# A change to a kernel

A Trainium2 kernel in raw Bass. Each change is traced through the code before it is run; then its result is given, and at the end why.

## The inputs

From the reference program:

~~~python
kernel_name = 'mk_macaron_d1_jaxref_r8_4f3afa'
~~~

The reference program's inputs, by name, type and shape:

~~~text
L0_attn_hidden_states: float32 [4, 256, 512]
L0_attn_Wq: float32 [512, 4096]
L0_attn_Wk: float32 [512, 1024]
L0_attn_Wv: float32 [512, 1024]
L0_attn_Wo: float32 [4096, 512]
L0_ffn_W: float32 [512, 512]
L0_ffn_lora_A: float32 [32, 512]
L0_ffn_lora_B: float32 [512, 32]
L0_ffn_magnitude: float32 [512]
~~~

## The kernel

This version passes the check below. Parts that the changes do not touch are left out, as marked.

~~~python
from contextlib import ExitStack
import concourse.bass as bass
from concourse import mybir
P = 128
B, N, HID = 4, 256, 512
H, KVH, D, W = 32, 8, 128, 64
R = 32
GRP = H // KVH
HEADS = GRP + 1
KT = HID // P
TOK = B * N // P
TT = N // P
NB = N // W
QW = GRP * D
UNITS = KVH * B
EPS = 1e-5
GATE_NORM = 16.0
MOST = 85.0 * GATE_NORM
FAR = -1.0e30
BIG = 3.0e38
F32 = mybir.dt.float32
F32R = mybir.dt.float32r
BF16 = mybir.dt.bfloat16
ALU = mybir.AluOpType
ACT = mybir.ActivationFunctionType
AX_X = mybir.AxisListType.X
KEYS = 5
DQ = KEYS * P
DSTEP = DQ + N
LIN_KEYS = (0, 1, 3, 4)
STATE_KEYS = 2
C_COS, C_SIN, C_WIN, C_LIN, C_ID, C_ONE = 0, TT * D, 2 * TT * D, 2 * TT * D + 3 * P, 2 * TT * D + 5 * P, 2 * TT * D + 6 * P
C_ALL = C_ONE + N
SPLIT_AT = ((0,), (1,), (2, 3), ())
WIN_OF_BLOCK = (0, 1, 2, 1)
def layer_program(nc, hs, wq, wk, wv, wo, fw, la, lb, mag, consts, out):
    ctx = ExitStack()
    with ctx:
        def sb(name, shape, dt=F32):
            return ctx.enter_context(nc.sbuf_tensor(name, shape, dt))
        def sem(name):
            return ctx.enter_context(nc.semaphore(name))
        def sems(name, n=2):
            return [sem(f"{name}{i}") for i in range(n)]
# ... lines 45 to 66 left out
        G = sb("G", [P, N])
# ... lines 68 to 74 left out
        mix = sb("mix", [P, 8, P])
        mT = sb("mT", [P, 8, P])
        o_bf = sb("o_bf", [P, TT, GRP, P], BF16)
        o_r = sb("o_r", [P, TT, GRP, P], F32R)
# ... lines 79 to 94 left out
        eff = wo_raw
        ff_hi = [w_hi[i][:, :, 0:HID] for i in (1, 0)]
        ff_lo = [w_lo[i][:, :, 0:HID] for i in (1, 0)]
        lbT = mT[0:R, 0:4, :].rearrange("p a b -> p (a b)")
        la_sb = mT[0:R, 4:8, :].rearrange("p a b -> p (a b)")
        lb_sb = k2[:, :].rearrange("p (c r) -> p c r", r=R)
        cos = cst[:, C_COS:C_SIN].rearrange("p (t d) -> p t d", d=D)
        sin = cst[:, C_SIN:C_WIN].rearrange("p (t d) -> p t d", d=D)
        win = cst[:, C_WIN:C_LIN].rearrange("p (n k) -> p n k", k=P)
        lin = cst[:, C_LIN:C_ID].rearrange("p (n k) -> p n k", k=P)
        ident = cst[:, C_ID:C_ONE]
        ones = cst[:, C_ONE:C_ALL]
        bank = [ctx.enter_context(nc.psum_tensor(f"bank{i}", [P, 512], F32)) for i in range(8)]
        q_bank, kv_bank = bank[0], bank[1]
        norm_bank = ((bank[0], bank[2]), (bank[1], bank[3]))
        turn_bank = bank[2:4]
        score_bank = bank[4:6]
        lin_bank = bank[6:8]
        x_in = sems("x_in", TOK)
        cst_in, fw_in, lora_in = sem("cst_in"), sem("fw_in"), sem("lora_in")
        lb_turned, lb_copied, ba_made, eff_made = sem("lb_turned"), sem("lb_copied"), sem("ba_made"), sem("eff_made")
        squared, rooted, scaled_c, eff_scaled = sem("squared"), sem("rooted"), sem("scaled_c"), sem("eff_scaled")
        fwt_turned, fwt_copied = sem("fwt_turned"), sem("fwt_copied")
        fw_hi_ready, fw_lo_ready = sem("fw_hi_ready"), sem("fw_lo_ready")
        stats_made, aggregated, eps_added = sems("stats_made", 3), sems("aggregated", 3), sems("eps_added", 3)
        dev_made, rstd_made, xn_made = sems("dev_made", 3), sems("rstd_made", 3), sems("xn_made", 3)
        xn_turned, xt_hi_made, xt_lo_made = sems("xn_turned", 3), sems("xt_hi_made", 3), sems("xt_lo_made", 3)
        ffn_made, ffn_added, stored = sem("ffn_made"), sem("ffn_added"), sem("stored")
        w_in = sems("w_in")
# ... lines 124 to 131 left out
        kraw_turned, kr_turned, ks_turned = sem("kraw_turned"), sem("kr_turned"), sem("ks_turned")
        kraw_copied, kr_copied, ks_copied = sem("kraw_copied"), sem("kr_copied"), sem("ks_copied")
        qr_turned, qr_copied, es_turned = sems("qr_turned"), sems("qr_copied"), sems("es_turned")
        abs_made, kexp_made, kln_made = sem("abs_made"), sem("kexp_made"), sem("kln_made")
# ... lines 136 to 141 left out
        lin_made, lin_masked, mixed = sems("lin_made"), sems("lin_masked"), sems("mixed")
        m_turned, m_copied, pv_made, o_copied, o_ready = (
            sems("m_turned"), sems("m_copied"), sems("pv_made"), sems("o_copied"), sems("o_ready"))
        out_made, out_added = sems("out_made"), sems("out_added")
        def over_units(eng, step):
            for b in range(B):
                step(0, b, first=b == 0, last=False)
            with eng.Fori(1, KVH - 1, 2) as g:
                for b in range(B):
                    step(g, b, first=False, last=False, odd=True)
                for b in range(B):
                    step(g + 1, b, first=False, last=False)
            for b in range(B):
                step(KVH - 1, b, first=False, last=b == B - 1, odd=True, last_group=True)
        block = ctx.enter_context(nc.Block())
        @block.sync
        def _(sp):
            sp.dma_start(cst[:, :], consts).then_inc(cst_in, 16)
            sp.dma_start(lb_sb, lb.rearrange("(c p) r -> p c r", p=P)).then_inc(lora_in, 16)
            sp.dma_start(la_sb, la).then_inc(lora_in, 16)
            sp.dma_start(fwt[:, :, :], fw.rearrange("(c p) i -> p c i", p=P)).then_inc(fw_in, 16)
            sp.dma_start(magc[:, :], mag).then_inc(fw_in, 16)
            for i in range(TOK):
                sp.dma_start(x[:, i, :], hs[i * P:(i + 1) * P, :]).then_inc(x_in[i], 16)
            def load_chunk(g, k):
                s = k % 2
                rows = slice(k * P, (k + 1) * P)
                sp.dma_start(w_raw[s][:, 0:QW], wq[rows, bass.ds(g * QW, QW)]).then_inc(w_in[s], 16)
                sp.dma_start(w_raw[s][:, QW:QW + D], wk[rows, bass.ds(g * D, D)]).then_inc(w_in[s], 16)
                sp.dma_start(w_raw[s][:, QW + D:], wv[rows, bass.ds(g * D, D)]).then_inc(w_in[s], 16)
            for k in range(KT):
                if k >= 2:
                    sp.wait_ge(w_hi_ready, k - 1)
                    sp.wait_ge(w_lo_ready, k - 1)
                load_chunk(0, k)
            sp.wait_ge(fwt_turned, KT)
            sp.dma_start(wo_raw[:, :, :], wo[0:QW, :].rearrange("(h d) n -> d h n", d=D)).then_inc(wo_in, 16)
            with sp.Fori(1, KVH) as g:
                for k in range(KT):
                    sp.wait_ge(w_hi_ready, g * KT + (k - 1))
                    sp.wait_ge(w_lo_ready, g * KT + (k - 1))
                    load_chunk(g, k)
                    if k == KT - 1:
                        sp.wait_ge(wo_hi_ready, g)
                        sp.wait_ge(wo_lo_ready, g)
                        sp.dma_start(wo_raw[:, :, :], wo[bass.ds(g * QW, QW), :].rearrange("(h d) n -> d h n", d=D))\
                          .then_inc(wo_in, 16)
            for i in range(TOK):
                sp.wait_ge(ffn_added, TOK + i + 1)
                sp.dma_start(out[i * P:(i + 1) * P, :], x[:, i, :]).then_inc(stored, 16)
            sp.wait_ge(stored, 16 * TOK)
        @block.tensor
        def _(pe):
            def three(dst, a_hi, a_lo, b_hi, b_lo, start, stop):
                pe.matmul(dst, a_hi, b_hi, start=start, stop=False)
                pe.matmul(dst, a_hi, b_lo, start=False, stop=False)
                return pe.matmul(dst, a_lo, b_hi, start=False, stop=stop)
            def turn_norm(r, i):
                pe.wait_ge(xn_made[r], i + 1)
                if i >= 2:
                    pe.wait_ge(xt_lo_made[r], i - 1)
                for k in range(KT):
                    t = pe.transpose(norm_bank[r % 2][i % 2][:, k * P:(k + 1) * P], xn[r % 2][i % 2][:, k * P:(k + 1) * P],
                                     ident)
                t.then_inc(xn_turned[r], 1)
            def ffn(f):
                i, second = f % TOK, f // TOK
                pe.wait_ge(xt_hi_made[2 * second], i + 1)
                pe.wait_ge(xt_lo_made[2 * second], i + 1)
                if i >= 2:
                    pe.wait_ge(ffn_added, f - 1)
                for k in range(KT):
                    if i == 0:
                        pe.wait_ge(fw_hi_ready, second * KT + k + 1)
                        pe.wait_ge(fw_lo_ready, second * KT + k + 1)
                    cols = slice(i * P, (i + 1) * P)
                    mm = three(score_bank[f % 2][:, :], xt_hi[:, k, cols], xt_lo[:, k, cols],
                               ff_hi[second][:, k, :], ff_lo[second][:, k, :], k == 0, k == KT - 1)
                mm.then_inc(ffn_made, 1)
            pe.wait_ge(cst_in, 16)
            pe.wait_ge(lora_in, 32)
            for c in range(KT):
                t = pe.transpose(bank[0][0:R, c * P:(c + 1) * P], lb_sb[:, c, :], ident)
            t.then_inc(lb_turned, 1)
            pe.wait_ge(lb_copied, 1)
            for c in range(KT):
                pe.matmul(bank[4 + c][:, :], lbT[:, c * P:(c + 1) * P], la_sb, start=True, stop=True).then_inc(ba_made, 1)
            for c in range(KT):
                pe.wait_ge(eff_scaled, c + 1)
                for k in range(KT):
                    t = pe.transpose(bank[k][:, c * P:(c + 1) * P], eff[:, c, k * P:(k + 1) * P], ident)
                t.then_inc(fwt_turned, 1)
            pe.wait_ge(fwt_copied, KT)
            for i in range(TOK + 4):
                if i < TOK:
                    turn_norm(0, i)
                if 0 <= i - 4 < TOK:
                    turn_norm(1, i - 4)
                if 0 <= i - 1 < TOK:
                    ffn(i - 1)
            def project(u, b, tile, wpar, new_weights, first=False):
                if new_weights is not None:
                    pe.wait_ge(w_hi_ready, new_weights)
                    pe.wait_ge(w_lo_ready, new_weights)
                i = b * TT + tile
                cols = slice(i * P, (i + 1) * P)
                if first and tile == 0:
                    for r in range(2):
                        pe.wait_ge(xt_hi_made[r], TOK)
                        pe.wait_ge(xt_lo_made[r], TOK)
                elif tile == 0:
                    pe.wait_ge(kraw_copied, u)
                else:
                    pe.wait_ge(q_copied[0], u + 1)
                for k in range(KT):
                    mm = three(q_bank[:, :], xt_hi[:, k, cols], xt_lo[:, k, cols],
                               w_hi[wpar][:, k, 0:QW], w_lo[wpar][:, k, 0:QW], k == 0, k == KT - 1)
                mm.then_inc(q_made[tile], 1)
                if tile == 0 and not first:
                    pe.wait_ge(kr_copied, u)
                if tile == 1 and not first:
                    pe.wait_ge(ks_copied, u)
                if tile == 1 and first:
                    pe.wait_ge(kv_copied[0], u + 1)
                for k in range(KT):
                    mm = three(kv_bank[:, 0:2 * D], xt_hi[:, k, cols], xt_lo[:, k, cols],
                               w_hi[wpar][:, k, QW:], w_lo[wpar][:, k, QW:], k == 0, k == KT - 1)
                mm.then_inc(kv_made[tile], 1)
            def output(u, b, wo_count, between=None):
                if b == 0:
                    pe.wait_ge(wo_hi_ready, wo_count)
                    pe.wait_ge(wo_lo_ready, wo_count)
                for tile in range(TT):
                    pe.wait_ge(o_ready[tile], u + 1)
                    for h in range(GRP):
                        pe.matmul(score_bank[tile][:, :], o_r[:, tile, h, :], wo_hi[:, h, :], start=h == 0, stop=False)
                        mm = pe.matmul(score_bank[tile][:, :], o_r[:, tile, h, :], wo_lo[:, h, :], start=False,
                                       stop=h == GRP - 1)
                    mm.then_inc(out_made[tile], 1)
                    if tile == 0 and between:
                        between()
            project(0, 0, 0, 0, KT, first=True)
            project(0, 0, 1, 0, None, first=True)
            def step(g, b, first, last, odd=False, last_group=False):
                u = g * B + b
                par = int(odd)
                nb, npar = (b + 1, par) if b + 1 < B else (0, 1 - par)
                vu = v[b % 2]
                pe.wait_ge(kv_copied[0], u + 1)
                pe.wait_ge(kv_copied[1], u + 1)
                for tile in range(TT):
                    t = pe.transpose(q_bank[:, tile * P:(tile + 1) * P], qk[tile][:, GRP, :], ident)
                t.then_inc(kraw_turned, 1)
                pe.wait_ge(roped[0], u + 1)
                pe.wait_ge(roped[1], u + 1)
                for tile in range(TT):
                    t = pe.transpose(kv_bank[:, tile * P:(tile + 1) * P], rc[tile][:, GRP, :], ident)
                t.then_inc(kr_turned, 1)
                for tile in range(TT):
                    if not first:
                        pe.wait_ge(m_copied[tile], u)
                    for h in range(GRP):
                        t = pe.transpose(turn_bank[tile][:, h * P:(h + 1) * P], rc[tile][:, h, :], ident)
                    t.then_inc(qr_turned[tile], 1)
                if not last:
                    project(u + 1, nb, 0, npar, (g + 2) * KT if b == B - 1 else None)
                for half in range(2):
                    pe.wait_ge(qr_copied[half], u + 1)
                    if not (isinstance(u, int) and u < 2):
                        pe.wait_ge(out_added[half], u - 1)
                    for n in (2 * half, 2 * half + 1):
                        for hp in range(2):
                            r = (n * 2 + hp) % 4
                            q = qrT[:, n, 2 * hp:2 * hp + 2, :].rearrange("p h t -> p (h t)")
                            if n == 2:
                                pe.matmul(score_bank[1][:, r * P:r * P + W], q, krT[:, 2 * W:3 * W], start=True, stop=True)
                                mm = pe.matmul(score_bank[1][:, r * P + W:(r + 1) * P], q, krT[:, W:2 * W],
                                               start=True, stop=True)
                            else:
                                mm = pe.matmul(score_bank[half][:, r * P:(r + 1) * P], q, krT[:, half * P:(half + 1) * P],
                                               start=True, stop=True)
                    mm.then_inc(scored[half], 1)
                for tile in range(TT):
# ... lines 325 to 328 left out
                if last:
                    pe.wait_ge(kr_copied, u + 1)
                else:
                    pe.wait_ge(kv_copied[0], u + 2)
                for tile in range(TT):
                    t = pe.transpose(kv_bank[:, tile * P:(tile + 1) * P], es[tile][:, GRP, :], ident)
                t.then_inc(ks_turned, 1)
                if not last:
                    project(u + 1, nb, 1, npar, None)
                pe.wait_ge(kg_made, u + 1)
                for half in range(2):
# ... lines 340 to 342 left out
                    for n in (2 * half, 2 * half + 1):
                        for hp in range(2):
                            r = (n * 2 + hp) % 4
                            mm = pe.matmul(lin_bank[half][:, r * P:(r + 1) * P],
                                           qg[:, n, 2 * hp:2 * hp + 2, :].rearrange("p h t -> p (h t)"),
                                           kg[:, LIN_KEYS[n], :], start=True, stop=True)
                    mm.then_inc(lin_made[half], 1)
                pe.transpose(turn_bank[0][:, 0:P], kg[:, STATE_KEYS, :], ident).then_inc(k2_turned, 1)
                def make_state():
                    pe.wait_ge(k2_copied, u + 1)
                    pe.matmul(turn_bank[1][:, 0:D], k2[:, :], vu[:, 0, :], start=True, stop=True).then_inc(state_made, 1)
                pe.wait_ge(masked[0], u + 1)
                pe.wait_ge(masked[1], u + 1)
                if first:
                    make_state()
                else:
                    pb = (b - 1) % B
                    output(u - 1, pb, g + 1 if pb == 0 else None, make_state)
                pe.wait_ge(state_copied, u + 1)
                for half in range(2):
                    pe.wait_ge(mixed[half], u + 1)
                    for r in range(4):
                        t = pe.transpose(turn_bank[half][:, r * P:(r + 1) * P], mix[:, 4 * half + r, :], ident)
                    t.then_inc(m_turned[half], 1)
                pe.wait_ge(m_copied[0], u + 1)
                pe.matmul(lin_bank[0][:, :], vu[:, 0, :], mT[:, 0:4, :], start=True, stop=True).then_inc(pv_made[0], 1)
                for n, half_cols in ((2, slice(0, 2 * P)), (3, slice(2 * P, 4 * P))):
                    pe.matmul(lin_bank[1][:, half_cols], state[:, n - 2, :],
                              qg[:, n, :, :], start=n == 2, stop=False, skip_group_check=True)
                pe.wait_ge(m_copied[1], u + 1)
                pe.wait_ge(v_mixed, u + 1)
                pe.matmul(lin_bank[1][:, 0:2 * P], vmix[:, :], mT[:, 4:6, :], start=False, stop=False, skip_group_check=True)
                pe.matmul(lin_bank[1][:, 2 * P:4 * P], vu[:, 1, :], mT[:, 6:8, :], start=False, stop=True,
                          skip_group_check=True).then_inc(pv_made[1], 1)
            over_units(pe, step)
            for tile in range(TT):
                pe.wait_ge(out_added[tile], UNITS - 1)
            output(UNITS - 1, B - 1, None)
            pe.wait_ge(m_copied[0], UNITS)
            pe.wait_ge(ks_copied, UNITS)
            pe.wait_ge(kraw_copied, UNITS)
            for i in range(TOK + 1):
                if i < TOK:
                    turn_norm(2, i)
                if i == 1:
                    for tile in range(TT):
                        pe.wait_ge(out_added[tile], UNITS)
                if i >= 1:
                    ffn(TOK + i - 1)
        @block.scalar
        def _(act):
            def root(r, i, n=1):
                act.wait_ge(eps_added[r], i + n)
                act.activation(dev[:, i:i + n], meanvar[:, i:i + n, 1], ACT.Sqrt).then_inc(dev_made[r], n)
            def copy_norm(r, i):
                act.wait_ge(xn_turned[r], i + 1)
                if r == 1:
                    act.wait_ge(ffn_made, i + 1)
                act.activation(xt_hi[:, :, i * P:(i + 1) * P],
                               norm_bank[r % 2][i % 2][:, :].rearrange("p (k t) -> p k t", k=KT),
                               ACT.Copy).then_inc(xt_hi_made[r], 1)
            def split_chunk(g, k, par):
                act.wait_ge(w_in[k % 2], (g * 2 + (k // 2 + 1)) * 48)
                act.activation(w_hi[par][:, k, :], w_raw[k % 2][:, :], ACT.Copy).then_inc(w_hi_ready, 1)
            act.wait_ge(lb_turned, 1)
            act.activation(lbT, bank[0][0:R, :], ACT.Copy).then_inc(lb_copied, 1)
            root(0, 0, TOK)
            for c in range(KT):
                act.wait_ge(eff_made, c + 1)
                if c >= 2:
                    act.wait_ge(squared, c - 1)
                act.activation(squares[c % 2], eff[:, c, :], ACT.Square, accum_out=norm2[:, c:c + 1]).then_inc(squared, 1)
            act.wait_ge(squared, KT)
            act.activation(colscale[:, :], norm2[:, :], ACT.Sqrt).then_inc(rooted, 1)
            for k in range(KT):
                if k < 2:
                    split_chunk(0, k, 0)
            act.wait_ge(fwt_turned, KT)
            for k in range(KT):
                act.activation(ff_hi[0][:, k, :], bank[k][:, :], ACT.Copy).then_inc(fw_hi_ready, 1)
            for k in range(KT):
                act.wait_ge(fw_lo_ready, k + 1)
                act.activation(fwt[:, k, :], bank[k][:, :], ACT.Copy).then_inc(fwt_copied, 1)
            for i in range(TOK + 4):
                if i < TOK:
                    copy_norm(0, i)
                if 0 <= i - 2 < TOK:
                    root(1, i - 2)
                if i in (1, 2):
                    split_chunk(0, i + 1, 0)
                if 0 <= i - 4 < TOK:
                    copy_norm(1, i - 4)
            def split_wo(g, first=False):
                act.wait_ge(wo_in, (g + 1) * 16)
                if not first:
                    act.wait_ge(out_made[1], g * B)
                act.activation(wo_hi[:, :, :], wo_raw[:, :, :], ACT.Copy).then_inc(wo_hi_ready, 1)
            def copy_projected(u, upar, tile, first=False):
                act.wait_ge(q_made[tile], u + 1)
                if not first:
                    act.wait_ge(rotated[tile], u)
                    act.wait_ge(es_made[tile], u)
                act.activation(qk[tile][:, 0:GRP, :].rearrange("p h d -> p (h d)"), q_bank[:, :], ACT.Copy)\
                   .then_inc(q_copied[tile], 1)
                act.wait_ge(kv_made[tile], u + 1)
                if not first:
                    act.wait_ge(kraw_turned, u)
                act.activation(qk[tile][:, GRP, :], kv_bank[:, 0:D], ACT.Copy)
                if not (isinstance(u, int) and u < 2):
                    act.wait_ge(pv_made[1], u - 1)
                    act.wait_ge(v_mixed, u - 1)
                act.activation(v[upar][:, tile, :], kv_bank[:, D:2 * D], ACT.Copy).then_inc(kv_copied[tile], 1)
            def exp_projected(u, tile, first=False):
                act.wait_ge(max_made[tile], u + 1)
                act.wait_ge(q_copied[tile], u + 1)
                act.wait_ge(kv_copied[tile], u + 1)
                if not first:
                    act.wait_ge(es_turned[tile], u)
                    act.wait_ge(ks_turned, u)
                    act.wait_ge(es_recip[tile], u)
                for h in range(HEADS):
                    a = act.activation(es[tile][:, h, :], qk[tile][:, h, :], ACT.Exp, bias=nmax[tile][:, h:h + 1],
                                       accum_out=esum[tile][:, h:h + 1])
                a.then_inc(es_made[tile], 1)
            act.preload_act_table_set("natural_log_exp_and_others")
            for tile in range(TT):
                copy_projected(0, 0, tile, first=True)
                exp_projected(0, tile, first=True)
            def step(g, b, first, last, odd=False, last_group=False):
                u = g * B + b
                par = int(odd)
                act.wait_ge(kraw_turned, u + 1)
                if not first:
                    act.wait_ge(logs_made, u)
                act.activation(krawT[:, :], q_bank[:, 0:N], ACT.Copy).then_inc(kraw_copied, 1)
                act.wait_ge(kr_turned, u + 1)
                if not first:
                    act.wait_ge(scored[1], u)
                act.activation(krT[:, :], kv_bank[:, 0:N], ACT.Copy).then_inc(kr_copied, 1)
                act.wait_ge(abs_made, u + 1)
                act.activation(lnk[:, :], lnk[:, :], ACT.Exp).then_inc(kexp_made, 1)
                for tile in range(TT):
# ... lines 485 to 498 left out
                if not first:
                    act.wait_ge(kg_made, u)
                act.activation(ksT[:, :], kv_bank[:, 0:N], ACT.Copy).then_inc(ks_copied, 1)
                if not last:
                    exp_projected(u + 1, 0)
# ... lines 504 to 520 left out
                if not first:
                    act.wait_ge(pv_made[1], u)
                act.activation(state[:, 0, :], turn_bank[1][:, 0:D], ACT.Copy)
                act.activation(state[:, 1, :], turn_bank[1][:, 0:D], ACT.Copy, scale=dec[:, DSTEP:DSTEP + 1])\
                   .then_inc(state_copied, 1)
                for half in range(2):
                    act.wait_ge(m_turned[half], u + 1)
                    if not first:
                        act.wait_ge(pv_made[half], u)
                    act.activation(mT[:, 4 * half:4 * half + 4, :].rearrange("p r q -> p (r q)"), turn_bank[half][:, :],
                                   ACT.Copy).then_inc(m_copied[half], 1)
                if not last:
                    exp_projected(u + 1, 1)
                if b == 0:
                    split_wo(g, first=first)
                if last_group:
                    act.activation(ff_hi[1][:, b, :], fwt[:, b, :], ACT.Copy).then_inc(fw_hi_ready, 1)
                for half in range(2):
                    act.wait_ge(pv_made[half], u + 1)
                    if not first:
                        act.wait_ge(o_ready[half], u)
                    act.activation(o_bf[:, half, :, :].rearrange("p h (n t) -> p h n t", n=2),
                                   lin_bank[half][:, :].rearrange("p (n h t) -> p h n t", n=2, h=GRP),
                                   ACT.Copy, scale=0.5).then_inc(o_copied[half], 1)
            over_units(act, step)
            for i in range(TOK + 3):
                if i < TOK:
                    root(2, i)
                if 0 <= i - 2 < TOK:
                    copy_norm(2, i - 2)
        @block.vector
        def _(dve):
            def statistics(r, i):
                if r == 0:
                    dve.wait_ge(x_in[i], 16)
                elif r == 1:
                    dve.wait_ge(ffn_added, i + 1)
                elif i >= TOK - TT:
                    dve.wait_ge(out_added[i % TT], UNITS)
                dve.bn_stats(stat[:, i, :], x[:, i, :]).then_inc(stats_made[r], 1)
                dve.wait_ge(stats_made[r], i + 1)
                if r >= 1:
                    dve.wait_ge(xn_made[r - 1], i + 1)
                dve.bn_aggr(meanvar[:, i, :], stat[:, i, :]).then_inc(aggregated[r], 1)
                dve.wait_ge(aggregated[r], i + 1)
                dve.tensor_scalar(meanvar[:, i, 1:2], meanvar[:, i, 1:2], EPS, None, ALU.add).then_inc(eps_added[r], 1)
            def invert_dev(r, i, n=1):
                dve.wait_ge(dev_made[r], i + n)
                dve.reciprocal(rstd[:, i:i + n], dev[:, i:i + n]).then_inc(rstd_made[r], n)
            def normalise(r, i):
                dve.wait_ge(rstd_made[r], i + 1)
                if i >= 2:
                    dve.wait_ge(xn_turned[r], i - 1)
                dve.tensor_scalar(xn[r % 2][i % 2], x[:, i, :], meanvar[:, i, 0:1], rstd[:, i:i + 1],
                                  ALU.subtract, ALU.mult).then_inc(xn_made[r], 1)
            def rest_norm(r, i):
                cols = slice(i * P, (i + 1) * P)
                dve.wait_ge(xt_hi_made[r], i + 1)
                dve.tensor_tensor(xt_lo[:, :, cols], norm_bank[r % 2][i % 2][:, :].rearrange("p (k t) -> p k t", k=KT),
                                  xt_hi[:, :, cols].bitcast(F32), ALU.subtract).then_inc(xt_lo_made[r], 1)
            def add_ffn(f):
                dve.wait_ge(ffn_made, f + 1)
                dve.tensor_tensor(x[:, f % TOK, :], score_bank[f % 2][:, :], x[:, f % TOK, :], ALU.add)\
                   .then_inc(ffn_added, 1)
            for i in range(TOK // 2):
                statistics(0, i)
            dve.wait_ge(fw_in, 32)
            for c in range(KT):
                dve.wait_ge(ba_made, c + 1)
                dve.tensor_tensor(eff[:, c, :], bank[4 + c][:, :], fwt[:, c, :], ALU.add).then_inc(eff_made, 1)
                statistics(0, TOK // 2 + c)
            invert_dev(0, 0, TOK)
            dve.wait_ge(rooted, 1)
            dve.reciprocal(norm2[:, :], colscale[:, :]).then_inc(scaled_c, 1)
            dve.wait_ge(scaled_c, 1)
            dve.scalar_tensor_tensor(out=colscale[:, :], in0=norm2[:, :], scalar=0.5, in1=magc[:, :],
                                     op0=ALU.mult, op1=ALU.mult).then_inc(scaled_c, 1)
            dve.wait_ge(scaled_c, 2)
            for c in range(KT):
                dve.tensor_scalar(eff[:, c, :], eff[:, c, :], colscale[:, c:c + 1], None, ALU.mult).then_inc(eff_scaled, 1)
            normalise(0, 0)
            normalise(0, 1)
            for k in range(KT):
                dve.wait_ge(fw_hi_ready, k + 1)
                dve.tensor_tensor(ff_lo[0][:, k, :], bank[k][:, :], ff_hi[0][:, k, :].bitcast(F32), ALU.subtract)\
                   .then_inc(fw_lo_ready, 1)
            for i in range(TOK + 4):
                if i < TOK:
                    rest_norm(0, i)
                if i + 2 < TOK:
                    normalise(0, i + 2)
                if 0 <= i - 2 < TOK:
                    add_ffn(i - 2)
                    statistics(1, i - 2)
                if 0 <= i - 3 < TOK:
                    invert_dev(1, i - 3)
                    normalise(1, i - 3)
                if 0 <= i - 4 < TOK:
                    rest_norm(1, i - 4)
            def prepare(u, tile, first=False):
                dve.wait_ge(q_copied[tile], u + 1)
                dve.wait_ge(kv_copied[tile], u + 1)
                if not first:
                    dve.wait_ge(es_made[tile], u)
                dve.tensor_reduce(nmax[tile][:, :], qk[tile][:, :, :], AX_X, ALU.max, negate=True)\
                   .then_inc(max_made[tile], 1)
                if not first:
                    dve.wait_ge(roped[tile], u)
                    dve.wait_ge(kr_turned, u)
                    dve.wait_ge(qr_turned[tile], u)
                dve.tensor_tensor(rc[tile][:, :, :], qk[tile][:, :, :],
                                  cos[:, tile, :].unsqueeze(1).to_broadcast([P, HEADS, D]), ALU.mult)
                for a, b in ((0, D // 2), (D // 2, 0)):
                    r = dve.tensor_tensor(rs[tile][:, :, a:a + D // 2], qk[tile][:, :, b:b + D // 2],
                                          sin[:, tile, a:a + D // 2].unsqueeze(1).to_broadcast([P, HEADS, D // 2]),
                                          ALU.mult)
                r.then_inc(rotated[tile], 1)
            def invert(u, tile, first=False):
                dve.wait_ge(es_made[tile], u + 1)
                if not first:
                    dve.wait_ge(es_scaled[tile], u)
                dve.reciprocal(erec[tile][:, :], esum[tile][:, :]).then_inc(es_recip[tile], 1)
            def add_output(u, b):
                for tile in range(TT):
                    i = b * TT + tile
                    dve.wait_ge(out_made[tile], u + 1)
                    dve.tensor_tensor(x[:, i, :], score_bank[tile][:, :], x[:, i, :], ALU.add).then_inc(out_added[tile], 1)
            for tile in range(TT):
                prepare(0, tile, first=True)
                invert(0, tile, first=True)
            def step(g, b, first, last, odd=False, last_group=False):
                u = g * B + b
                dve.wait_ge(kraw_copied, u + 1)
                dve.scalar_tensor_tensor(out=lnk[:, :], in0=krawT[:, :], scalar=-1.0, in1=krawT[:, :],
                                         op0=ALU.mult, op1=ALU.min).then_inc(abs_made, 1)
                dve.wait_ge(kv_copied[0], u + 1)
                dve.wait_ge(kv_copied[1], u + 1)
                if not first:
                    dve.wait_ge(pv_made[1], u)
                dve.tensor_copy(vmix[0:W, :], v[b % 2][0:W, 1, :])
                dve.tensor_copy(vmix[W:P, :], v[b % 2][W:P, 0, :]).then_inc(v_mixed, 1)
                dve.wait_ge(kln_made, u + 1)
                dve.scalar_tensor_tensor(out=logs[:, :], in0=krawT[:, :], scalar=0.0, in1=lnk[:, :],
                                         op0=ALU.min, op1=ALU.subtract).then_inc(logs_made, 1)
# ... lines 665 to 680 left out
                dve.wait_ge(dec_made, u + 1)
                dve.tensor_scalar(dec[:, :], dec[:, :], MOST, None, ALU.min).then_inc(dec_bounded, 1)
                if not last:
                    prepare(u + 1, 0)
                for half in range(2):
                    dve.wait_ge(scored[half], u + 1)
                    dve.nop(nofuse=True)
                    for r in range(4 * half, 4 * half + 4):
                        m = dve.tensor_tensor_reduce(sc[:, r, :], score_bank[half][:, (r % 4) * P:(r % 4 + 1) * P],
# ... lines 690 to 693 left out
                for tile in range(TT):
                    dve.wait_ge(es_turned[tile], u + 1)
                    if not first:
                        dve.wait_ge(lin_made[tile], u)
                        dve.wait_ge(pv_made[1], u)
                    dve.tensor_tensor(qg[:, 2 * tile:2 * tile + 2, :, :].rearrange("p n h t -> p h n t"),
                                      turn_bank[tile][:, :].rearrange("p (h n t) -> p h n t", h=GRP, n=2),
                                      dec[:, DQ + tile * P:DQ + (tile + 1) * P].rearrange("p (n t) -> p n t", n=2)
                                      .unsqueeze(1).to_broadcast([P, GRP, 2, W]),
                                      ALU.mult).then_inc(qg_made[tile], 1)
                dve.wait_ge(ks_copied, u + 1)
                if not first:
                    dve.wait_ge(lin_made[1], u)
# ... lines 707 to 713 left out
                for half in range(2):
# ... lines 715 to 720 left out
                    dve.tensor_tensor(mix[:, rows, :].rearrange("p (n h) k -> p n h k", n=2),
                                      lin_bank[half][:, :].rearrange("p (n h k) -> p n h k", n=2, h=2),
                                      lin.unsqueeze(2).to_broadcast([P, 2, 2, P]), ALU.min).then_inc(lin_masked[half], 1)
                    dve.wait_ge(e_recip[half], u + 1)
                    dve.wait_ge(lin_masked[half], u + 1)
                    for r in range(4 * half, 4 * half + 4):
                        m = dve.scalar_tensor_tensor(out=mix[:, r, :], in0=sc[:, r, :], scalar=srec[:, r:r + 1],
                                                     in1=mix[:, r, :], op0=ALU.mult, op1=ALU.add)
                    m.then_inc(mixed[half], 1)
                if not last:
                    prepare(u + 1, 1)
                if not first:
                    add_output(u - 1, (b - 1) % B)
                if not last:
                    invert(u + 1, 1)
            over_units(dve, step)
            add_output(UNITS - 1, B - 1)
            for i in range(TOK + 4):
                if i < TOK:
                    statistics(2, i)
                if 0 <= i - 1 < TOK:
                    invert_dev(2, i - 1)
                    normalise(2, i - 1)
                if 0 <= i - 2 < TOK:
                    rest_norm(2, i - 2)
                if 0 <= i - 4 < TOK:
                    add_ffn(TOK + i - 4)
        @block.gpsimd
        def _(pool):
            def split_chunk(g, k, par):
                pool.wait_ge(w_hi_ready, g * KT + (k + 1))
                pool.tensor_tensor(w_lo[par][:, k, :], w_raw[k % 2][:, :], w_hi[par][:, k, :].bitcast(F32), ALU.subtract)\
                    .then_inc(w_lo_ready, 1)
            def split_wo(g):
                pool.wait_ge(wo_hi_ready, g + 1)
                pool.tensor_tensor(wo_lo[:, :, :], wo_raw[:, :, :], wo_hi[:, :, :].bitcast(F32), ALU.subtract)\
                    .then_inc(wo_lo_ready, 1)
            def rope(u, tile):
                pool.wait_ge(rotated[tile], u + 1)
                pool.tensor_tensor(rc[tile][:, :, :], rc[tile][:, :, :], rs[tile][:, :, :], ALU.add)\
                    .then_inc(roped[tile], 1)
            def scale(u, tile):
                pool.wait_ge(es_recip[tile], u + 1)
                pool.tensor_tensor(es[tile][:, :, :], es[tile][:, :, :],
                                   erec[tile][:, :].unsqueeze(2).to_broadcast([P, HEADS, D]), ALU.mult)\
                    .then_inc(es_scaled[tile], 1)
            for k in range(KT):
                split_chunk(0, k, 0)
            for tile in range(TT):
                rope(0, tile)
                scale(0, tile)
            def step(g, b, first, last, odd=False, last_group=False):
                u = g * B + b
                par = int(odd)
                if not last:
                    rope(u + 1, 0)
                    scale(u + 1, 0)
                if not last_group:
                    for k in SPLIT_AT[b]:
                        split_chunk(g + 1, k, 1 - par)
                if not last:
                    rope(u + 1, 1)
                    scale(u + 1, 1)
                for half in range(2):
                    pool.wait_ge(o_copied[half], u + 1)
                    if not first:
                        pool.wait_ge(out_made[half], u)
                    pool.nop(nofuse=True)
                    pool.tensor_copy(o_r[:, half, :, :], o_bf[:, half, :, :]).then_inc(o_ready[half], 1)
                if b == 0:
                    split_wo(g)
                if last_group:
                    pool.wait_ge(fw_hi_ready, KT + b + 1)
                    pool.tensor_tensor(ff_lo[1][:, b, :], fwt[:, b, :], ff_hi[1][:, b, :].bitcast(F32), ALU.subtract)\
                        .then_inc(fw_lo_ready, 1)
            over_units(pool, step)
def shape_constants():
# ... lines 798 to 800 left out
    inv = np.float32(1.0) / np.power(np.float32(10000.0), np.float32(2.0) * half / np.float32(D))
    fr = np.arange(N, dtype=np.float32)[:, None] * inv[None, :].astype(np.float32)
    cos, sin = np.cos(fr), np.sin(fr)
    for t in range(TT):
        rows = slice(t * P, (t + 1) * P)
        c[:, C_COS + t * D:C_COS + (t + 1) * D] = np.concatenate([cos[rows], cos[rows]], 1)
        c[:, C_SIN + t * D:C_SIN + (t + 1) * D] = np.concatenate([-sin[rows], sin[rows]], 1)
    t = np.arange(P)[:, None] % W
    k = np.arange(P)[None, :]
    own, back = k % W <= t, k % W >= t
    early = k < W
# ... lines 812 to 819 left out
def kernel(L0_attn_hidden_states, L0_attn_Wq, L0_attn_Wk, L0_attn_Wv, L0_attn_Wo, L0_ffn_W, L0_ffn_lora_A,
# ... lines 821 to 833 left out
    args = [nc.dram_tensor(name, a.shape, mybir.dt.from_np(a.dtype), kind="ExternalInput").ap()
            for name, a in arrays.items()]
    args.append(nc.dram_tensor("out_dram", (B * N, HID), F32, kind="ExternalOutput").ap())
# ... lines 837 to 840 left out
~~~

## The check

Each version is built for the chip and then run in the instruction-level simulator with its race detector on. The run must end, and the outputs must be finite and agree with the reference within bounds. A version can fail by a data race, a semaphore race, a deadlock, NaN or inf, wrong values, a read of memory that it has not written, or a refusal by the build. The simulator fills memory that was never written with NaN and refuses most reads of bytes that still belong to an earlier tile.

## Change 1, to the kernel above

~~~diff
--- before.py
+++ after.py
@@ -106,7 +106,7 @@
         ones = cst[:, C_ONE:C_ALL]
         bank = [ctx.enter_context(nc.psum_tensor(f"bank{i}", [P, 512], F32)) for i in range(8)]
         q_bank, kv_bank = bank[0], bank[1]
-        norm_bank = ((bank[0], bank[2]), (bank[1], bank[3]))
+        norm_bank = (bank[2:4], bank[6:8])
         turn_bank = bank[2:4]
         score_bank = bank[4:6]
         lin_bank = bank[6:8]
@@ -232,23 +232,24 @@
                     t = pe.transpose(bank[k][:, c * P:(c + 1) * P], eff[:, c, k * P:(k + 1) * P], ident)
                 t.then_inc(fwt_turned, 1)
             pe.wait_ge(fwt_copied, KT)
-            for i in range(TOK + 4):
+            for i in range(TOK + 2):
                 if i < TOK:
                     turn_norm(0, i)
-                if 0 <= i - 4 < TOK:
-                    turn_norm(1, i - 4)
                 if 0 <= i - 1 < TOK:
                     ffn(i - 1)
+                if 0 <= i - 4 < TOK - TT:
+                    turn_norm(1, i - 4)
             def project(u, b, tile, wpar, new_weights, first=False):
                 if new_weights is not None:
                     pe.wait_ge(w_hi_ready, new_weights)
                     pe.wait_ge(w_lo_ready, new_weights)
                 i = b * TT + tile
                 cols = slice(i * P, (i + 1) * P)
+                if first:
+                    pe.wait_ge(xt_hi_made[1], tile + 1)
+                    pe.wait_ge(xt_lo_made[1], tile + 1)
                 if first and tile == 0:
-                    for r in range(2):
-                        pe.wait_ge(xt_hi_made[r], TOK)
-                        pe.wait_ge(xt_lo_made[r], TOK)
+                    pass
                 elif tile == 0:
                     pe.wait_ge(kraw_copied, u)
                 else:
@@ -280,8 +281,12 @@
                     mm.then_inc(out_made[tile], 1)
                     if tile == 0 and between:
                         between()
-            project(0, 0, 0, 0, KT, first=True)
-            project(0, 0, 1, 0, None, first=True)
+            for tile in range(TT):
+                project(0, 0, tile, 0, KT if tile == 0 else None, first=True)
+                turn_norm(1, TOK - TT + tile)
+            for i in range(TT, TOK):
+                pe.wait_ge(xt_hi_made[1], i + 1)
+                pe.wait_ge(xt_lo_made[1], i + 1)
             def step(g, b, first, last, odd=False, last_group=False):
                 u = g * B + b
                 par = int(odd)
@@ -364,11 +369,11 @@
                     for r in range(4):
                         t = pe.transpose(turn_bank[half][:, r * P:(r + 1) * P], mix[:, 4 * half + r, :], ident)
                     t.then_inc(m_turned[half], 1)
-                pe.wait_ge(m_copied[0], u + 1)
-                pe.matmul(lin_bank[0][:, :], vu[:, 0, :], mT[:, 0:4, :], start=True, stop=True).then_inc(pv_made[0], 1)
                 for n, half_cols in ((2, slice(0, 2 * P)), (3, slice(2 * P, 4 * P))):
                     pe.matmul(lin_bank[1][:, half_cols], state[:, n - 2, :],
                               qg[:, n, :, :], start=n == 2, stop=False, skip_group_check=True)
+                pe.wait_ge(m_copied[0], u + 1)
+                pe.matmul(lin_bank[0][:, :], vu[:, 0, :], mT[:, 0:4, :], start=True, stop=True).then_inc(pv_made[0], 1)
                 pe.wait_ge(m_copied[1], u + 1)
                 pe.wait_ge(v_mixed, u + 1)
                 pe.matmul(lin_bank[1][:, 0:2 * P], vmix[:, :], mT[:, 4:6, :], start=False, stop=False, skip_group_check=True)
@@ -376,19 +381,17 @@
                           skip_group_check=True).then_inc(pv_made[1], 1)
             over_units(pe, step)
             for tile in range(TT):
+                pe.wait_ge(m_copied[tile], UNITS)
+                turn_norm(2, tile)
+            for tile in range(TT):
                 pe.wait_ge(out_added[tile], UNITS - 1)
             output(UNITS - 1, B - 1, None)
-            pe.wait_ge(m_copied[0], UNITS)
-            pe.wait_ge(ks_copied, UNITS)
-            pe.wait_ge(kraw_copied, UNITS)
-            for i in range(TOK + 1):
-                if i < TOK:
-                    turn_norm(2, i)
-                if i == 1:
-                    for tile in range(TT):
-                        pe.wait_ge(out_added[tile], UNITS)
-                if i >= 1:
-                    ffn(TOK + i - 1)
+            for tile in range(TT):
+                pe.wait_ge(out_added[tile], UNITS)
+            for i in range(TOK):
+                if i + TT < TOK:
+                    turn_norm(2, i + TT)
+                ffn(TOK + i)
         @block.scalar
         def _(act):
             def root(r, i, n=1):
@@ -406,7 +409,6 @@
                 act.activation(w_hi[par][:, k, :], w_raw[k % 2][:, :], ACT.Copy).then_inc(w_hi_ready, 1)
             act.wait_ge(lb_turned, 1)
             act.activation(lbT, bank[0][0:R, :], ACT.Copy).then_inc(lb_copied, 1)
-            root(0, 0, TOK)
             for c in range(KT):
                 act.wait_ge(eff_made, c + 1)
                 if c >= 2:
@@ -414,6 +416,8 @@
                 act.activation(squares[c % 2], eff[:, c, :], ACT.Square, accum_out=norm2[:, c:c + 1]).then_inc(squared, 1)
             act.wait_ge(squared, KT)
             act.activation(colscale[:, :], norm2[:, :], ACT.Sqrt).then_inc(rooted, 1)
+            for i in range(0, TOK, TOK // 2):
+                root(0, i, TOK // 2)
             for k in range(KT):
                 if k < 2:
                     split_chunk(0, k, 0)
@@ -423,14 +427,14 @@
             for k in range(KT):
                 act.wait_ge(fw_lo_ready, k + 1)
                 act.activation(fwt[:, k, :], bank[k][:, :], ACT.Copy).then_inc(fwt_copied, 1)
-            for i in range(TOK + 4):
+            for i in range(TOK + 2):
                 if i < TOK:
                     copy_norm(0, i)
                 if 0 <= i - 2 < TOK:
                     root(1, i - 2)
                 if i in (1, 2):
                     split_chunk(0, i + 1, 0)
-                if 0 <= i - 4 < TOK:
+                if 0 <= i - 4 < TOK - TT:
                     copy_norm(1, i - 4)
             def split_wo(g, first=False):
                 act.wait_ge(wo_in, (g + 1) * 16)
@@ -467,6 +471,8 @@
             act.preload_act_table_set("natural_log_exp_and_others")
             for tile in range(TT):
                 copy_projected(0, 0, tile, first=True)
+                copy_norm(1, TOK - TT + tile)
+            for tile in range(TT):
                 exp_projected(0, tile, first=True)
             def step(g, b, first, last, odd=False, last_group=False):
                 u = g * B + b
@@ -543,11 +549,11 @@
                                    lin_bank[half][:, :].rearrange("p (n h t) -> p h n t", n=2, h=GRP),
                                    ACT.Copy, scale=0.5).then_inc(o_copied[half], 1)
             over_units(act, step)
-            for i in range(TOK + 3):
-                if i < TOK:
-                    root(2, i)
-                if 0 <= i - 2 < TOK:
-                    copy_norm(2, i - 2)
+            root(2, 0, TOK - TT)
+            for i in range(TOK):
+                copy_norm(2, i)
+                if i < TT:
+                    root(2, TOK - TT + i)
         @block.vector
         def _(dve):
             def statistics(r, i):
@@ -588,8 +594,8 @@
             for c in range(KT):
                 dve.wait_ge(ba_made, c + 1)
                 dve.tensor_tensor(eff[:, c, :], bank[4 + c][:, :], fwt[:, c, :], ALU.add).then_inc(eff_made, 1)
-                statistics(0, TOK // 2 + c)
-            invert_dev(0, 0, TOK)
+            for i in range(TOK // 2, TOK - 1):
+                statistics(0, i)
             dve.wait_ge(rooted, 1)
             dve.reciprocal(norm2[:, :], colscale[:, :]).then_inc(scaled_c, 1)
             dve.wait_ge(scaled_c, 1)
@@ -598,24 +604,27 @@
             dve.wait_ge(scaled_c, 2)
             for c in range(KT):
                 dve.tensor_scalar(eff[:, c, :], eff[:, c, :], colscale[:, c:c + 1], None, ALU.mult).then_inc(eff_scaled, 1)
+            invert_dev(0, 0, TOK // 2)
             normalise(0, 0)
             normalise(0, 1)
+            statistics(0, TOK - 1)
             for k in range(KT):
                 dve.wait_ge(fw_hi_ready, k + 1)
                 dve.tensor_tensor(ff_lo[0][:, k, :], bank[k][:, :], ff_hi[0][:, k, :].bitcast(F32), ALU.subtract)\
                    .then_inc(fw_lo_ready, 1)
-            for i in range(TOK + 4):
+            for i in range(TOK + 2):
                 if i < TOK:
                     rest_norm(0, i)
+                if i == 1:
+                    invert_dev(0, TOK // 2, TOK // 2)
                 if i + 2 < TOK:
                     normalise(0, i + 2)
                 if 0 <= i - 2 < TOK:
                     add_ffn(i - 2)
                     statistics(1, i - 2)
-                if 0 <= i - 3 < TOK:
-                    invert_dev(1, i - 3)
-                    normalise(1, i - 3)
-                if 0 <= i - 4 < TOK:
+                    invert_dev(1, i - 2)
+                    normalise(1, i - 2)
+                if 0 <= i - 4 < TOK - TT:
                     rest_norm(1, i - 4)
             def prepare(u, tile, first=False):
                 dve.wait_ge(q_copied[tile], u + 1)
@@ -647,6 +656,8 @@
                     dve.tensor_tensor(x[:, i, :], score_bank[tile][:, :], x[:, i, :], ALU.add).then_inc(out_added[tile], 1)
             for tile in range(TT):
                 prepare(0, tile, first=True)
+                rest_norm(1, TOK - TT + tile)
+            for tile in range(TT):
                 invert(0, tile, first=True)
             def step(g, b, first, last, odd=False, last_group=False):
                 u = g * B + b
@@ -734,17 +745,28 @@
                 if not last:
                     invert(u + 1, 1)
             over_units(dve, step)
+            for i in range(TOK - TT):
+                statistics(2, i)
+            invert_dev(2, 0, TOK - TT)
+            for tile in range(TT):
+                normalise(2, tile)
+            for tile in range(TT):
+                rest_norm(2, tile)
             add_output(UNITS - 1, B - 1)
-            for i in range(TOK + 4):
+            for tile in range(TT):
+                normalise(2, TT + tile)
+            for tile in range(TT):
+                statistics(2, TOK - TT + tile)
+            for i in range(TT, TOK + 1):
                 if i < TOK:
-                    statistics(2, i)
-                if 0 <= i - 1 < TOK:
-                    invert_dev(2, i - 1)
-                    normalise(2, i - 1)
-                if 0 <= i - 2 < TOK:
-                    rest_norm(2, i - 2)
-                if 0 <= i - 4 < TOK:
-                    add_ffn(TOK + i - 4)
+                    rest_norm(2, i)
+                if i == TT:
+                    for tile in range(TT):
+                        invert_dev(2, TOK - TT + tile)
+                if i + TT < TOK:
+                    normalise(2, i + TT)
+                add_ffn(TOK + i - TT)
+            add_ffn(2 * TOK - 1)
         @block.gpsimd
         def _(pool):
             def split_chunk(g, k, par):
~~~

### Trace

1. The diff, hunk by hunk.
- `norm_bank` becomes banks 2,3 (even r) and 6,7 (odd r).
- PE front loop: `range(TOK + 2)`, round 1 turns stop at i=5. `project` first waits are per tile.
- PE turns 6 and 7 of round 1 are interleaved with the first two projections, then come waits for tiles 2..7.
- PE step: the state matmuls into lin_bank[1] move before the wait on `m_copied[0]`.
- PE tail: `turn_norm(2, 0..1)` precede `output(UNITS-1)`, and three waits are dropped.
- ACT: round 0 roots are split 4+4 and moved after `rooted`. `copy_norm(1, 6..7)` is moved. The tail is `root(2, 0, 6)`, then copies with two roots between them.
- DVE: statistics are rearranged at the start, round 1 is shortened, rest 6 and 7 are placed after `prepare`, and the tail is rebuilt.

2. Start-up with TOK=8, KT=4. DVE makes statistics(0, 0..3), then 4..6, and waits `rooted`. ACT needs only `lb_turned`, `eff_made` and `squared` before `rooted`, so the wait is met. `root(0,0,4)` waits eps_added[0] >= 4, already there. `root(0,4,4)` waits 8. DVE passes `invert_dev(0,0,4)` (dev_made 4), normalises 0 and 1 (rstd_made 4), then runs `statistics(0, 7)`, giving 8 with no wait on ACT in between. ACT is released and makes ff_hi. At i=1 `invert_dev(0,4,4)` waits dev_made 8, and normalise(0,4) first needs rstd_made 5 at i=2. The counts fit.

3. Front loop, banks. `pe.wait_ge(fwt_copied, KT)` precedes the first write of bank 2, and ACT waits `fw_lo_ready` before each of those copies, so both readers of banks 0..3 are done. Banks 6 and 7 last held the LoRA product, read before `eff_made`. PE has since waited on `eff_scaled`, a later DVE increment. VectorE is strict FIFO by the Trainium skill's queue statement (PSUM page), so that closes.

4. Front loop, counts.
- i=4: PE turns (0,4), runs ffn(3) (ffn_added >= 2, made by DVE at i=3), then turns (1,0), since xn_made[1] is already 1. DVE at i=4 reaches normalise(1,2), which waits xn_turned[1] >= 1, met by that turn. ACT's root(1,2) needs eps_added[1] >= 3 from statistics(1,2), which comes before the matching invert. Its copy_norm(1,0) then feeds rest_norm(1,0).
- i=9: normalise(1,7) waits xn_turned[1] >= 6. PE's turn(1,5) needs xn_made[1] >= 6 and xt_lo_made[1] >= 4, both from DVE i=7. It moves.
- `copy_norm(1, i)` keeps `ffn_made` >= i+1 before overwriting xt_hi columns.

5. First projections. Tile 0 waits xt_hi/lo_made[1] >= 1, tile 1 waits 2; they read columns 0 and 1 only. turn_norm(1,6) waits xn_made[1] 7 and xt_lo_made[1] 5. ACT alternates copy_projected and copy_norm in the same order as PE's outputs, and DVE alternates prepare and rest_norm. No queue asks for something behind itself: exp_projected comes after both copies, and invert comes after both rests. The added waits up to xt_lo_made[1] >= 8 free banks 6 and 7 before `lin_made`. The xn definition is in left-out lines, so whether it shares bytes with rc, rs or mix cannot be settled.

6. Do the moved state matmuls overwrite lin_bank[1] too early? `pe.wait_ge(mixed[half], u + 1)` for both halves precedes them. mixed[1] follows DVE's read of lin_bank[1] into mix. `pe.wait_ge(state_copied, u + 1)` covers state. The start=True clear touches bank 7 only, while the pv_made[0] matmul is in bank 6. The clear by `n == 2` is still first in its bank. Closed.

7. Tail, statistics. DVE's last step is u=31 and its add_output(30) writes x[:,4] and x[:,5]. statistics(2,4) then reads x[:,4] with no wait on out_added, since `i >= TOK - TT` is false. Four earlier rounds waited for stats_made and aggregated of later DVE instructions, and FIFO completion puts add_output(30) before them. That is ordered.

8. Tail, PE. `turn_norm(2, tile)` into banks 2,3 waits m_copied[tile] >= 32, the last reader of those banks. It needs xn_made[2] >= tile+1. DVE gets there through invert_dev(2,0,6), needing dev_made[2] >= 6 from `root(2, 0, TOK - TT)`, which waits eps_added[2] >= 6, made by statistics(2, 0..5). ACT reaches that root after unit 31's copies, whose o_ready >= 31 output(30) has already waited for. So xn_turned[2] reaches 2.

9. Tail, ACT against DVE. After root(2,0,6), ACT issues at i=0 `copy_norm(2, 0)`, giving xt_hi_made[2]=1, then since 0 < TT `root(2, 6)`. That is `act.wait_ge(eps_added[r], i + n)` with i=6, n=1: eps_added[2] >= 7. Who makes the seventh? DVE's `statistics(2, TOK - TT + tile)` with tile=0. DVE's order is: statistics 0..5, invert_dev, normalise 0 and 1, rest_norm(2,0), rest_norm(2,1), add_output(31), normalise 2 and 3, then statistics(2,6).

10. rest_norm(2,1) starts with `dve.wait_ge(xt_hi_made[r], i + 1)`, which is xt_hi_made[2] >= 2. The second increment comes from ACT's copy_norm(2,1), at i=1, behind root(2,6) in the same queue. So ACT holds at eps_added[2] = 6 waiting for 7, and DVE holds at xt_hi_made[2] = 1 waiting for 2.

11. Can another increment break it? eps_added[2] is raised only in statistics(2, ...) and xt_hi_made[2] only in copy_norm(2, ...). Both queues are in program order, so neither wait can be skipped. The values do not depend on timing. PE meanwhile issues output(31) and then stops at `out_added[tile]` >= 32, since add_output(31) sits behind rest_norm(2,1). SP waits for ffn_added >= 9 and never stores.

12. Weighing. The front, the reordered state matmuls and the banks hold in the printed lines. The possible sharing of xn with unit buffers stays unseen. The cycle between ACT's root(2,6) and DVE's rest_norm(2,1) is certain on every schedule, so the forecast is a deadlock in the closing FFN phase.

Verdict before the run: it deadlocks (chance of passing: 3 in 100).

### Result

The version deadlocked.

~~~text
DeadlockException: Deadlock detected!
simulate(): machine quiescent with 17 timeline(s) still parked — deadlock:
  core 0 I-158: parked on SemWait { wait: SyncWait { sync_type: semaphore, id: 151, ant_name: Some("ffn_added"), wait_mode: sem_ge_imm, wait_value: Some(9), wait_reg: None }, receive_overhead_ns: 0 }
  core 0 I-2941: parked on SemWait { wait: SyncWait { sync_type: semaphore, id: 234, ant_name: Some("out_added0"), wait_mode: sem_ge_imm, wait_value: Some(32), wait_reg: None }, receive_overhead_ns: 12 }
  core 0 I-4761: parked on SemWait { wait: SyncWait { sync_type: semaphore, id: 131, ant_name: Some("eps_added2"), wait_mode: sem_ge_imm, wait_value: Some(7), wait_reg: None }, receive_overhead_ns: 8 }
  core 0 I-6628: parked on SemWait { wait: SyncWait { sync_type: semaphore, id: 146, ant_name: Some("xt_hi_made2"), wait_mode: sem_ge_imm, wait_value: Some(2), wait_reg: None }, receive_overhead_ns: 7 }
[cut]
~~~

## Trying a fix

Steps 9 and 10 found it: `eps_added2` at 7 is ACT's `root(2, 6)`, and `xt_hi_made2` at 2 is DVE's `rest_norm(2, 1)`. PE's `out_added0` at 32 and SP's `ffn_added` at 9 follow. Both early copies must precede the first late root.

~~~diff
--- before.py
+++ after.py
@@ -553,6 +553,6 @@
             for i in range(TOK):
                 copy_norm(2, i)
-                if i < TT:
-                    root(2, TOK - TT + i)
+                if 1 <= i <= TT:
+                    root(2, TOK - TT + i - 1)
         @block.vector
         def _(dve):
~~~

ACT now issues copies 0 and 1, root 6, copy 2, root 7. DVE passes `rest_norm(2, 1)`, adds the output and makes statistics 6 and 7 before needing copy 2; both inversions follow `rest_norm(2, 2)`. `dev_made[2]` still reaches 8, and the PE's later waits are met. Left over is the tail that had not run, and any bytes that `xn` shares in left-out lines. A pass is likely. Chance of passing: 85 in 100.

The patched version passed the check.

The run confirms that the cycle is gone and the tail ends with values in bounds; the patched version was not run on a chip. The patch cures the fault: the first late root moves one copy later, and the alternation of copies and roots stays. "Both early copies must precede the first late root" is too strong: DVE's `rest_norm(2, 1)` could instead stand behind `statistics(2, 6)`.

## Why change 1 failed

The deciding rule comes from the code: each queue meets its waits in written order, and among the printed lines only `statistics` raises `eps_added[2]` and only `copy_norm` raises `xt_hi_made[2]`. Before the change, DVE's closing loop put `statistics(2, i)` ahead of `rest_norm(2, i - 2)`, and ACT put `root(2, i)` ahead of `copy_norm(2, i - 2)`, so both queues kept one order. A chip would hang too (not run): the Trainium skill's page on debugging hangs names unsatisfiable semaphore waits as a cause.

The trace in hindsight. The forecast before the first run was right: steps 9 and 10 decided it, and step 11 predicted the waits of PE and SP. Step 1's "three waits are dropped" is false of one: the wait on `m_copied[0]` at `UNITS` moves ahead of `turn_norm(2, 0)`, and only those on `ks_copied` and `kraw_copied` go. Step 5 left open whether xn shares bytes with unit buffers, its definition being left out; the patched version keeps that order and passed, so the simulator saw no race there, which says nothing of a chip.

To carry over. When queues wait on each other, write them side by side with the semaphore values, and check that no awaited increment stands behind a wait that itself needs, directly or through other queues, an increment behind the wait it would release.
